# A change to a kernel

A Trainium2 kernel in Tile for eight cores. Each change is traced through the code before it is run; then its result is given, and at the end why.

## The inputs

From the reference program:

~~~python
kernel_name = 'mk_adj_resnorm_d2_adj_128_bdc0b7'
~~~

The reference program's inputs, by name, type and shape, before any split over the cores:

~~~text
x: bfloat16 [32, 512, 128]
adj: bfloat16 [512, 512]
L0_gnn_weight_1: bfloat16 [128, 128, 7]
L1_gnn_w3_w: bfloat16 [128, 256]
L1_gnn_w3_b: bfloat16 [128]
L1_gnn_u3_w: bfloat16 [128, 128]
L1_gnn_u3_b: bfloat16 [128]
L1_gnn_w4_w: bfloat16 [128, 256]
L1_gnn_w4_b: bfloat16 [128]
L1_gnn_w5_w: bfloat16 [128, 256]
L1_gnn_w5_b: bfloat16 [128]
L1_gnn_u5_w: bfloat16 [128, 128]
L1_gnn_u5_b: bfloat16 [128]
~~~

## The kernel

This version passes the check below.

~~~python
import concourse.bass as bass
import concourse.tile as tile
from concourse import mybir
from concourse.masks import make_identity
ACT = mybir.ActivationFunctionType
ALU = mybir.AluOpType
BF = mybir.dt.bfloat16
F32 = mybir.dt.float32
NB = 4
T = 4
def input_shard_spec():
    return {"x": (("core_a", "core_b", "hbm"), None, None)}
def kernel(tc, ins, outs):
    nc = tc.nc
    x, adj, w = ins["x"], ins["adj"], ins["L0_gnn_weight_1"]
    out = outs[0]
    with (
        tc.sbuf_pool(name="const", bufs=1) as cp,
        tc.sbuf_pool(name="work", bufs=1) as wp,
        tc.psum_pool(name="ps", bufs=1) as pp,
    ):
        adj_sb = cp.tile([128, T, 512], BF, name="adj_sb")
        nc.sync.dma_start(out=adj_sb[:], in_=adj[:, :].rearrange("(p t) j -> p t j", t=T))
        x_sb = cp.tile([128, NB, T, 128], BF, name="x_sb")
        for b in range(NB):
            nc.scalar.dma_start(out=x_sb[:, b], in_=x[b].rearrange("(p t) c -> p t c", t=T))
        w_sb = cp.tile([128, 128, 7], BF, name="w_sb")
        nc.sync.dma_start(out=w_sb[:], in_=w[:, :, :])
        w3 = cp.tile([128, 256], BF, name="w3")
        w4 = cp.tile([128, 256], BF, name="w4")
        w5 = cp.tile([128, 256], BF, name="w5")
        u3 = cp.tile([128, 128], BF, name="u3")
        u5 = cp.tile([128, 128], BF, name="u5")
        for t_, nm in ((w3, "w3_w"), (w4, "w4_w"), (w5, "w5_w"), (u3, "u3_w"), (u5, "u5_w")):
            nc.gpsimd.dma_start(out=t_[:], in_=ins["L1_gnn_" + nm][:, :])
        brow = cp.tile([1, 5, 128], BF, name="brow")
        for i, nm in enumerate(("w3_b", "w4_b", "w5_b", "u3_b", "u5_b")):
            nc.gpsimd.dma_start(out=brow[:, i], in_=ins["L1_gnn_" + nm][:].rearrange("(a c) -> a c", a=1))
        ident = cp.tile([128, 128], BF, name="ident")
        make_identity(nc, ident[:])
        nident = cp.tile([128, 128], BF, name="nident")
        nc.vector.tensor_scalar(nident[:], ident[:], -1.0, None, ALU.mult)
        cmat = cp.tile([128, 128], BF, name="cmat")
        nc.vector.tensor_scalar(cmat[:], ident[:], 1.0 / 128, None, ALU.subtract)
        one = cp.tile([1, 1], BF, name="one")
        nc.vector.memset(one[:], 1.0)
        mhalf = cp.tile([128, T], F32, name="mhalf")
        nc.vector.memset(mhalf[:], -0.5)
        at = cp.tile([128, T, T, 128], BF, name="at")
        for s in range(T):
            ps = pp.tile([128, T, 128], BF, name=f"at_ps{s}", tag="ta", bufs=2)
            for t in range(T):
                nc.tensor.transpose(ps[:, t], adj_sb[:, t, s::T], ident[:])
            if s % 2:
                nc.scalar.copy(at[:, s], ps[:])
            else:
                nc.vector.tensor_copy(at[:, s], ps[:])
        xt = cp.tile([128, NB, T, 128], BF, name="xt")
        for b in range(NB):
            ps = pp.tile([128, T, 128], BF, name=f"xt_ps{b}", tag="ta", bufs=2)
            for t in range(T):
                nc.tensor.transpose(ps[:, t], x_sb[:, b, t], ident[:])
            if b % 2:
                nc.scalar.copy(xt[:, b], ps[:])
            else:
                nc.vector.tensor_copy(xt[:, b], ps[:])
        wm = cp.tile([128, 4, 128], F32, name="wm")
        nc.gpsimd.tensor_copy(wm[:, 0], w_sb[:, :, 0])
        nc.gpsimd.tensor_tensor(
            wm[:, 1:4],
            w_sb[:, :, 1:4].rearrange("p o k -> p k o"),
            w_sb[:, :, 4:7].rearrange("p o k -> p k o"),
            ALU.add,
        )
        wsum = cp.tile([128, 4], F32, name="wsum")
        nc.vector.tensor_reduce(wsum[:], wm[:], mybir.AxisListType.X, ALU.add)
        wmean = cp.tile([128, 4], F32, name="wmean")
        nc.vector.tensor_scalar(wmean[:], wsum[:], 1.0 / 128, None, ALU.mult)
        wc = cp.tile([128, 4, 128], BF, name="wc")
        for k in range(4):
            nc.vector.tensor_scalar(wc[:, k], wm[:, k], wmean[:, k : k + 1], None, ALU.subtract)
        wps = pp.tile([128, 4, 128], F32, name="wps", tag="m", bufs=2)
        def wmm(o, terms):
            for i, (l, r) in enumerate(terms):
                nc.tensor.matmul(o, lhsT=l, rhs=r, start=(i == 0), stop=(i == len(terms) - 1))
        def halves(t_, i_):
            return [(t_[:, 0:128], i_[:]), (t_[:, 128:256], i_[:])]
        wmm(wps[:, 0], halves(w4, ident))
        wmm(wps[:, 1], halves(w3, ident) + halves(w4, nident))
        wmm(wps[:, 2], halves(w5, ident))
        wmm(wps[:, 3], [(u3[:], ident[:])])
        lw = cp.tile([128, 5, 128], BF, name="lw")
        nc.vector.tensor_copy(lw[:, 0:4], wps[:])
        ups = pp.tile([128, 136], F32, name="ups", tag="m", bufs=2)
        wmm(ups[:, 0:128], [(u5[:], ident[:])])
        for i, (a, c) in enumerate(((1, 3), (0, 3), (2, 4))):
            wmm(ups[:, 128 + i : 129 + i], [(brow[:, a], one[:]), (brow[:, c], one[:])])
        nc.vector.tensor_copy(lw[:, 4], ups[:, 0:128])
        bias = cp.tile([128, 3], F32, name="bias")
        nc.vector.tensor_copy(bias[:], ups[:, 128:131])
        def stage(k, prev):
            s_new = wp.tile([128, T, NB, 128], BF, name=f"s{k}")
            for t in range(T):
                ps = pp.tile([128, NB, 128], F32, name=f"s{k}_ps{t}", tag="m", bufs=2)
                first = True
                if prev is not None:
                    for s in range(T):
                        nc.tensor.matmul(ps[:], lhsT=at[:, s, t], rhs=prev[:, s], start=first, stop=False, skip_group_check=True)
                        first = False
                for b in range(NB):
                    nc.tensor.matmul(ps[:, b], lhsT=xt[:, b, t], rhs=wc[:, k], start=first, stop=(b == NB - 1), skip_group_check=True)
                    first = False
                if t % 2:
                    nc.scalar.copy(s_new[:, t], ps[:])
                else:
                    nc.vector.tensor_copy(s_new[:, t], ps[:])
            return s_new
        s3 = stage(3, None)
        s2 = stage(2, s3)
        s1 = stage(1, s2)
        def norm(ps, dst, nm):
            ss = wp.tile([128, T], F32, name=f"ss{nm}", tag="ss", bufs=4)
            rs = wp.tile([128, T], F32, name=f"rs{nm}", tag="rs", bufs=4)
            for t in range(T):
                junk = wp.tile([128, 128], BF, name=f"junk{nm}_{t}", tag="junk", bufs=4)
                nc.scalar.activation(junk[:], ps[:, t], ACT.Square, scale=128.0**-0.5, accum_out=ss[:, t : t + 1])
            nc.gpsimd.tensor_scalar(ss[:], ss[:], 1e-5, None, ALU.add)
            nc.gpsimd.tensor_tensor(rs[:], ss[:], mhalf[:], ALU.pow)
            for t in range(T):
                if t % 2:
                    nc.scalar.activation(dst[:, t], ps[:, t], ACT.Copy, scale=rs[:, t : t + 1])
                else:
                    nc.vector.tensor_scalar(dst[:, t], ps[:, t], rs[:, t : t + 1], None, ALU.mult)
        def to_feature(src, nm, tag="ta"):
            ps = pp.tile([128, T, 128], BF, name=f"tp{nm}", tag=tag, bufs=2)
            for t in range(T):
                nc.tensor.transpose(ps[:, t], src[:, t], ident[:])
            return ps
        hn, ht, x2t = [], [], []
        for b in range(NB):
            ps = pp.tile([128, T, 128], F32, name=f"y{b}", tag="m", bufs=2)
            for t in range(T):
                for s in range(T):
                    nc.tensor.matmul(ps[:, t], lhsT=at[:, s, t], rhs=s1[:, s, b], start=(s == 0), stop=False, skip_group_check=True)
                nc.tensor.matmul(ps[:, t], lhsT=xt[:, b, t], rhs=wc[:, 0], start=False, stop=False, skip_group_check=True)
                nc.tensor.matmul(ps[:, t], lhsT=xt[:, b, t], rhs=cmat[:], start=False, stop=True, skip_group_check=True)
            h = wp.tile([128, T, 128], BF, name=f"hn{b}_0", tag=f"hn{b}", bufs=2)
            norm(ps, h, f"a{b}")
            tp = to_feature(h, f"x{b}")
            hT = cp.tile([128, T * 128], BF, name=f"x2t{b}")
            nc.vector.tensor_copy(hT[:], tp[:].rearrange("p t c -> p (t c)"))
            hn.append(h)
            ht.append(hT)
            x2t.append(hT)
        W4, D34, W5, U3, U5 = (lw[:, i] for i in range(5))
        every = cp.tile([128, 8, NB, T * 128], BF, name="every")
        mine = [cp.tile([128, T, 128], BF, name=f"mine{b}") for b in range(NB)]
        for step in range(5):
            for b in range(NB):
                nm = f"{step}_{b}"
                hT = ht[b]
                mps = pp.tile([128, 512], F32, name=f"m{nm}", tag="m", bufs=2)
                for s in range(T):
                    nc.tensor.matmul(mps[:], lhsT=hn[b][:, s], rhs=at[:, s].rearrange("q t p -> q (t p)"), start=(s == 0), stop=(s == T - 1))
                m = wp.tile([128, 512], BF, name=f"ms{nm}", tag="ms", bufs=4)
                nc.scalar.copy(m[:], mps[:])
                rz = pp.tile([128, 512], F32, name=f"rz{nm}", tag="rz", bufs=2)
                nc.tensor.matmul(rz[:], lhsT=U3, rhs=hT[:], start=True, stop=False, skip_group_check=True)
                nc.tensor.matmul(rz[:], lhsT=W4, rhs=m[:], start=False, stop=True, skip_group_check=True)
                r = wp.tile([128, 512], BF, name=f"r{nm}", tag="r", bufs=4)
                nc.scalar.activation(r[:], rz[:], ACT.Sigmoid, bias=bias[:, 0:1])
                nc.tensor.matmul(rz[:], lhsT=D34, rhs=m[:], start=False, stop=True, skip_group_check=True)
                z = wp.tile([128, 512], BF, name=f"z{nm}", tag="z", bufs=4)
                nc.scalar.activation(z[:], rz[:], ACT.Sigmoid, bias=bias[:, 1:2])
                rh = wp.tile([128, 512], BF, name=f"rh{nm}", tag="rh", bufs=4)
                nc.vector.tensor_tensor(rh[:], r[:], hT[:], ALU.mult)
                hv = pp.tile([128, 512], F32, name=f"hv{nm}", tag="hv", bufs=2)
                nc.tensor.matmul(hv[:], lhsT=W5, rhs=m[:], start=True, stop=False)
                nc.tensor.matmul(hv[:], lhsT=U5, rhs=rh[:], start=False, stop=True)
                g = wp.tile([128, 512], BF, name=f"g{nm}", tag="g", bufs=4)
                nc.scalar.activation(g[:], hv[:], ACT.Tanh, bias=bias[:, 2:3])
                d = wp.tile([128, 512], BF, name=f"d{nm}", tag="d", bufs=4)
                nc.vector.tensor_tensor(d[:], g[:], hT[:], ALU.subtract)
                e = wp.tile([128, 512], BF, name=f"e{nm}", tag="e", bufs=4)
                nc.vector.tensor_tensor(e[:], d[:], z[:], ALU.mult)
                if step < 4:
                    hT2 = wp.tile([128, 512], BF, name=f"ht{nm}", tag=f"ht{b}", bufs=2)
                    nc.vector.tensor_tensor(hT2[:], hT[:], e[:], ALU.add)
                    tp = to_feature(hT2[:].rearrange("p (t c) -> p t c", t=T), f"h{nm}")
                    h2 = wp.tile([128, T, 128], BF, name=f"hn{nm}", tag=f"hn{b}", bufs=2)
                    nc.vector.tensor_copy(h2[:], tp[:])
                    ht[b], hn[b] = hT2, h2
                else:
                    ps = pp.tile([128, T, 128], F32, name=f"f{b}", tag="m", bufs=2)
                    for t in range(T):
                        sl = slice(t * 128, (t + 1) * 128)
                        for i, src in enumerate((x2t[b], hT, e)):
                            nc.tensor.matmul(ps[:, t], lhsT=src[:, sl], rhs=cmat[:], start=(i == 0), stop=(i == 2), skip_group_check=True)
                    norm(ps, mine[b], f"f{b}")
        o_view = out[:, :, :].rearrange("(r b) (p t) c -> p r b (t c)", b=NB, t=T)
        for b in range(NB):
            with tc.collective(replica_groups=[list(range(8))], shared_outs=[every[:, :, b]], sems=1, stream=b) as cc:
                (recv,) = cc.sems
                n = cc.remote_dma_broadcast_einops(every[:, :, b], mine[b][:].rearrange("p t c -> p (t c)"), remote_sem=recv, repeat="R p f -> S p R f")
                cc.wait_inc(recv, n, acquire=[every[:, :, b]])
            nc.sync.dma_start(out=o_view[:, :, b], in_=every[:, :, b])
~~~

## The check

Each version is built for the chip and then run in the instruction-level simulator with its race detector on. The run must end, and the outputs must be finite and agree with the reference within bounds. A version can fail by a data race, a semaphore race, a deadlock, NaN or inf, wrong values, a read of memory that it has not written, or a refusal by the build. The simulator fills memory that was never written with NaN and refuses most reads of bytes that still belong to an earlier tile. Tile gives a tile its slot at its first write; tiles of one tag take their slots in the order in which the code first writes them, while other ready work may be reordered; a deadlock over slots is found when the kernel is built.

## Change 1, to the kernel above

~~~diff
--- before.py
+++ after.py
@@ -1,6 +1,7 @@
 import concourse.bass as bass
 import concourse.tile as tile
 from concourse import mybir
+from concourse.libnrt import PhysicalAddress, get_dma_mask_from_physical, logical_to_physical_core_id
 from concourse.masks import make_identity
 ACT = mybir.ActivationFunctionType
 ALU = mybir.AluOpType
@@ -198,9 +199,22 @@
                             nc.tensor.matmul(ps[:, t], lhsT=src[:, sl], rhs=cmat[:], start=(i == 0), stop=(i == 2), skip_group_check=True)
                     norm(ps, mine[b], f"f{b}")
         o_view = out[:, :, :].rearrange("(r b) (p t) c -> p r b (t c)", b=NB, t=T)
+        own = out[0:NB].rearrange("b (p t) c -> p b (t c)", t=T)
         for b in range(NB):
             with tc.collective(replica_groups=[list(range(8))], shared_outs=[every[:, :, b]], sems=1, stream=b) as cc:
                 (recv,) = cc.sems
-                n = cc.remote_dma_broadcast_einops(every[:, :, b], mine[b][:].rearrange("p t c -> p (t c)"), remote_sem=recv, repeat="R p f -> S p R f")
-                cc.wait_inc(recv, n, acquire=[every[:, :, b]])
-            nc.sync.dma_start(out=o_view[:, :, b], in_=every[:, :, b])
+                for arm in tc.SwitchCoreId([mybir.EngineType.Pool], n=128):
+                    rank = arm.logical % 8
+                    root = PhysicalAddress.from_phys(logical_to_physical_core_id(arm.logical - rank, arm.node_id_4), arm.node_id_4)
+                    if rank:
+                        cc.remote_dma(every[:, rank, b], mine[b][:].rearrange("p t c -> p (t c)"), remote_sem=recv, pid=root.pnc, routing_id=root.rid,
+                                      dma_engine_mask=get_dma_mask_from_physical(arm.pa.phys, root.phys))
+                    else:
+                        cc.wait_entry_barrier(synchronizes=[every[:, :, b]])
+                        n = 0
+                        for r in range(1, 8):
+                            peer = PhysicalAddress.from_phys(logical_to_physical_core_id(arm.logical + r, arm.node_id_4), arm.node_id_4)
+                            n += get_dma_mask_from_physical(peer.phys, arm.pa.phys).bit_count()
+                        cc.wait_inc(recv, n, acquire=[every[:, :, b]])
+            nc.sync.dma_start(out=o_view[:, 1:8, b], in_=every[:, 1:8, b])
+            nc.sync.dma_start(out=own[:, b], in_=mine[b][:].rearrange("p t c -> p (t c)"))
~~~

### Trace

1. The diff by hunk.
   - Import hunk: adds `PhysicalAddress`, `get_dma_mask_from_physical` and `logical_to_physical_core_id`.
   - `own = out[0:NB].rearrange(...)`: a view of the first four batch rows of `out`, shape [128, 4, 512].
   - Collective body: the broadcast of `mine[b]` into `every[:, :, b]` on all eight cores becomes a 128-arm switch on the Pool engine. Arms with `rank != 0` send to one slot on a root core. Arms with `rank == 0` wait for entry and then on `recv`.
   - Output: `every[:, 1:8, b]` goes to `o_view[:, 1:8, b]`, and `mine[b]` goes to `own[:, b]`, both on the sync queue and outside the switch. No PSUM bank, pool tag or compute line changes.

2. Shapes and indices. `o_view` splits the leading dimension of `out` as (r b) with b=4, so rank r and batch b name row 4r+b. `o_view[:, 1:8, b]` has shape [128, 7, 512] and covers rows 4+b, 8+b, up to 28+b. `own[:, b]` has shape [128, 512] and covers row b. For b=0 the rows are 4, 8, ..., 28 and 0. For b=3 they are 7, 11, ..., 31 and 3. All 32 rows are named once per core, so the two output DMAs do not overlap and need no order between them.

3. The sender arm. For rank 1 and b=0, the source is `mine[0]` as [128, 512] bf16 and the destination is `every[:, 1, 0]`, also [128, 512]. For rank 7 and b=3 the destination is `every[:, 7, 3]`. Each slot is 1024 bytes per partition, and the seven senders to a root have seven different second indices. No two senders meet on a byte. Slot 0 of the root is never sent, and the root's output takes that part from `mine[b]`, which `norm(ps, mine[b], f"f{b}")` writes in full over t=0..3.

4. Does the source exist before it is sent? `mine[b]` is written by Scalar for t=1,3 and by Vector for t=0,2. The remote DMA names `mine[b]` as its operand, so the dependency tracker sees a read of a tile with four earlier writes. The local store of `mine[b]` to `own` names it too. Both are reads, so they need no order between each other.

5. Semaphore count. Could the root wait for the wrong total? A sender passes `dma_engine_mask=get_dma_mask_from_physical(arm.pa.phys, root.phys)`, with itself as source and the root as destination. The root sums `get_dma_mask_from_physical(peer.phys, arm.pa.phys).bit_count()` over r=1..7, again with peer as source and root as destination. For logical core 0 the peers are logical 1..7; for logical core 8 they are 9..15. Inside a sender arm, `arm.logical - rank` gives 0 for logical 5 and 8 for logical 13. The masks pair off one to one. If each participating engine posts +1, as the Trainium skill's DMA page describes for ordinary DMA completion, the sum is the full count. How `remote_dma` posts is not printed. Each b has its own `recv` and `stream=b`, so one collective's arrivals do not fill another's wait.

6. Waiting for ever? The root arm calls `cc.wait_entry_barrier(synchronizes=[every[:, :, b]])` and then `wait_inc`. A sender has no wait printed in its arm. Whether `remote_dma` takes the ready signal itself is not shown, and nothing printed makes a sender wait on the root's later work. The root's `wait_inc` needs only the seven sends, so no cycle shows in these lines.

7. The X-bar hazard. The Trainium skill's hang page describes crossbar transposes meeting remote writes. Every transpose in this kernel is `nc.tensor.transpose`, which runs on TensorE. No DMA asks for a transpose, so that case does not arise.

8. The root's read. `nc.sync.dma_start(out=o_view[:, 1:8, b], in_=every[:, 1:8, b])` follows `cc.wait_inc(recv, n, acquire=[every[:, :, b]])`. `every[:, :, b]` is in `shared_outs`, so the store depends on the collective. On rank 0 all seven slots have been written by the time the full n has arrived.

9. Non-root reads. Who writes `every[:, 1:8, b]` on rank 3? In the unchanged kernel each core's broadcast lands in all eight cores. Now every `remote_dma` carries `pid=root.pnc, routing_id=root.rid`, so data lands only in rank 0's SBUF. The arm on rank 3 has no `wait_inc` and no write into its own `every`. No memset or other line writes `every`: its only mentions are the `cp.tile` call, the collective and the store.

10. Following that to the output. The store sits after the `for arm` loop, at the level of the `with`, so all eight cores run it. On ranks 1..7, for each b from 0 to 3, it reads 7 × 1024 bytes per partition that nobody wrote on that core. `shared_outs` lets Tile treat the bytes as produced, so the builder need not object. `every` has its own slot in a `bufs=1` pool, so an earlier tile's leftover bytes are not the issue. The bytes are never-written memory, which the simulator fills with NaN, and they reach rows 4..31 of that core's `out`.

11. The `own` store on those cores. Rank 3 writes its four results to rows 0..3 of its `out`, though its batches belong at rows 12..15. That would be finite but wrong data, met beside the unwritten read. The rows are meaningful only on rank 0, so the change relies on nothing but rank 0's output being compared. The printed lines do not say which cores' outputs are compared.

12. Weighing. The send slots, mask totals and root-side order hold together. The certain fault, on every schedule, is that seven cores read `every[:, 1:8, b]` with no writer. It comes before the misplaced `own` rows matter, and its symptom would be NaN in those cores' outputs. The version would survive only if non-root outputs and unwritten reads there are left out of the check. The forecast is a failure through a read of memory never written.

Verdict before the run: it reads memory that it has not written, or goes out of bounds (chance of passing: 42 in 100).

### Result

The version read memory that it had not written, or went out of bounds.

~~~text
concourse.bass_interp.WorkerFailure: Worker process crashed during simulation: 2 (exit code 1), 7 (exit code 1)
Worker 2 raised RuntimeError: Attempt to read data for sbuf tensor every_529 (id: 63) accessed memory that's uninitialized
(The other workers' errors are in this exception's `raised`, and on stderr.)
~~~

## Why change 1 failed

Another version passed the same check. Against the failing version:

~~~diff
--- before.py
+++ after.py
@@ -203,7 +203,7 @@
         for b in range(NB):
             with tc.collective(replica_groups=[list(range(8))], shared_outs=[every[:, :, b]], sems=1, stream=b) as cc:
                 (recv,) = cc.sems
-                for arm in tc.SwitchCoreId([mybir.EngineType.Pool], n=128):
+                for arm in tc.SwitchCoreId([mybir.EngineType.Pool, mybir.EngineType.SP], n=128):
                     rank = arm.logical % 8
                     root = PhysicalAddress.from_phys(logical_to_physical_core_id(arm.logical - rank, arm.node_id_4), arm.node_id_4)
                     if rank:
@@ -216,5 +216,5 @@
                             peer = PhysicalAddress.from_phys(logical_to_physical_core_id(arm.logical + r, arm.node_id_4), arm.node_id_4)
                             n += get_dma_mask_from_physical(peer.phys, arm.pa.phys).bit_count()
                         cc.wait_inc(recv, n, acquire=[every[:, :, b]])
-            nc.sync.dma_start(out=o_view[:, 1:8, b], in_=every[:, 1:8, b])
-            nc.sync.dma_start(out=own[:, b], in_=mine[b][:].rearrange("p t c -> p (t c)"))
+                        nc.sync.dma_start(out=own[:, b], in_=mine[b][:].rearrange("p t c -> p (t c)"))
+                        nc.sync.dma_start(out=o_view[:, 1:8, b], in_=every[:, 1:8, b])
~~~

The message names an uninitialized read of sbuf tensor `every_529` on worker 2, with worker 7 also crashing. The access is `nc.sync.dma_start(out=o_view[:, 1:8, b], in_=every[:, 1:8, b])`, the only local read of `every`. It stands after the switch, so all eight cores run it.

Every `cc.remote_dma` is aimed at `pid=root.pnc`, so only rank 0 receives slots 1 to 7. Ranks 1 to 7 have no writer of their own `every`. The earlier broadcast, which filled it on every core, protected the store of `every` in the passing kernel. No wait can help: by the tools' rule, a dependent after the join waits for the largest count over the arms, and the join pads the other arms up to it. That orders the read but supplies no data.

The rule deciding the case is the check's: memory must be written before it is read. The repair adds SP to the switch and puts both stores in the `rank == 0` arm. This cures it, since only the core holding the data reads it.

On a chip, non-root cores would store leftover SBUF bytes into `out` (not run). Whether that harms depends on whether those cores' `out` is separate or used, which the code does not show.

The trace in hindsight. The forecast was right. Steps 9 and 10 decided it: the data lands only on the root, yet the store runs on every core.

Step 12 is false in "its symptom would be NaN in those cores' outputs": the simulator stopped at the read, with "accessed memory that's uninitialized". Step 10's "they reach rows 4..31" falls for the same reason. Step 1 is false where it says that the root arms wait "on `recv`": `cc.wait_inc` only declares the count and holds no engine in the arm. Here the store of `every` waits, as a later access of the buffer in `acquire=`, so step 8's order on the root comes from `acquire=[every[:, :, b]]` and not, as that step says, from `shared_outs`. The row, slot and byte counts recompute correctly.

Step 5's posting rule and step 10's account of `shared_outs` were guesses. The passing version keeps the count and wait lines, so its pass supports steps 5 and 6 in the simulator. Step 11's misplaced `own` rows are absent there, because that store sits in the root arm.

To carry over. When a broadcast to all cores becomes a gather to one root, check every later reader of the receive buffer: a store left after the core switch still runs on cores that received nothing.
